# A change to a kernel

A Trainium2 kernel in raw Bass. Each change is traced through the code before it is run; then its result is given, and at the end why.

## The inputs

The reference program's inputs, by name, type and shape:

~~~text
L0_attn_x: float32 [4, 512, 128]
L0_attn_Wq: float32 [128, 128]
L0_attn_bq: float32 [128]
L0_attn_Wk: float32 [2, 128, 128]
L0_attn_bk: float32 [2, 128]
L0_attn_Wv: float32 [2, 128, 128]
L0_attn_bv: float32 [2, 128]
L0_attn_Wo: float32 [128, 128]
L0_attn_bo: float32 [128]
L0_attn_ln_g: float32 [128]
L0_attn_ln_b: float32 [128]
L0_ffn_gate_w: float32 [32, 128]
L0_ffn_gate_bias: float32 [32]
L0_ffn_expert_gate: float32 [32, 64, 128]
L0_ffn_expert_up: float32 [32, 64, 128]
L0_ffn_expert_down: float32 [32, 128, 64]
L0_ffn_shared_gate: float32 [128, 128]
L0_ffn_shared_up: float32 [128, 128]
L0_ffn_shared_down: float32 [128, 128]
L1_attn_W_up: float32 [128, 128]
L1_attn_W_v: float32 [128, 128]
L1_attn_W_proj: float32 [128, 128]
L1_attn_identity: float32 [128]
L1_attn_W_scan_raw: float32 [128, 128]
L1_ffn_gate_w: float32 [8, 128]
L1_ffn_gate_b: float32 [8]
L1_ffn_w1: float32 [8, 128, 512]
L1_ffn_b1: float32 [8, 512]
L1_ffn_w2: float32 [8, 512, 128]
L1_ffn_b2: float32 [8, 128]
~~~

## The kernel

This version passes the check below. Parts that the changes do not touch are left out, as marked.

~~~python
from contextlib import ExitStack
import numpy as np
import concourse.bass as bass
from concourse import mybir
F32 = mybir.dt.float32
BF16 = mybir.dt.bfloat16
F32R = mybir.dt.float32r
ALU = mybir.AluOpType
ACT = mybir.ActivationFunctionType
AX_X = mybir.AxisListType.X
P = 128
B, N = 4, 512
TB = N // P
NT = B * TB
E0, I0 = 32, 64
PAIRS = E0 * I0 // P
GROUPS, GE = 4, 8
TOP0 = 8
E1, H1 = 8, 512
HC = H1 // P
HEADS, HD = 16, 8
LANES, LD = 4, 32
LEVELS = 9
PAD = N // 2
LN_EPS = 1e-5
RMS_EPS = 1e-8
# ... lines 27 to 33 stand in the diff
         (4.15415638, -3.08875796, 0.578332236), (3.85835916, -2.88082531, 0.554631634),
         (3.0495984, -2.2849888, 0.487060827), (2.11205594, -1.49383647, 0.400102503),
         (1.87838366, -1.2537545, 0.375375648), (1.87500002, -1.25000002, 0.375000005)]
POLAR_PER_BATCH = len(POLAR) // B
POLAR_AT = 5
BQ, LN_G, LN_B, IDENTITY, BK = 0, 1, 2, 3, 4
N_COLS = 6
BV, BO = 0, 2 * P
N_ROWS = 3 * P
UNITS = PAIRS + 1
RING = 3
def item(n):
    return B + n
def downs(n):
    return n // PAIRS * UNITS + 1 + n % PAIRS + 1
def after(engine, semaphore, value):
    if not isinstance(value, int) or value > 0:
        engine.wait_ge(semaphore, value)
def build(nc, x_d, cols_d, rows_d, gate0_bias_d, gate1_bias_d, attn_w_d, gate0_d, wg_d, wu_d, wd_d,
          scan_raw_d, l1_w_d, gate1_d, w1_d, b1_d, w2_d, b2_d, out_d):
    ctx = ExitStack()
    with ctx:
        def sb(name, shape, dt=F32):
            return ctx.enter_context(nc.sbuf_tensor(name, shape, dt))
        def sem(name):
            return ctx.enter_context(nc.semaphore(name))
        shared = sb("shared", [P, SHARED])
        used = {0: 0, 1: 0}
        def carve(layer, shape):
            size = int(np.prod(shape[1:]))
            v = shared[:, used[layer]:used[layer] + size]
            used[layer] += size
            assert used[layer] <= SHARED
            dims = "abcdef"[:len(shape) - 1]
            if len(dims) > 1:
                v = v.rearrange(f"p ({' '.join(dims)}) -> p {' '.join(dims)}", **dict(zip(dims, shape[1:])))
            return v
        bank = [ctx.enter_context(nc.psum_tensor(f"bank{k}", [P, 512], F32)) for k in range(8)]
        G, U, GB, AT, Y, MISC = (0, 1), (2, 3), 4, 5, 6, 7
        cols = sb("cols", [P, N_COLS])
        rows = sb("rows", [P, N_ROWS])
        gate0_bias = sb("gate0_bias", [P, E0])
        gate1_bias = sb("gate1_bias", [P, E1])
        gate0_w = sb("gate0_w", [P, E0])
# ... lines 78 to 86 stand in the diff
        ones = sb("ones", [P, P])
        inv_lane = sb("inv_lane", [P, TB, LANES])
# ... lines 89 to 96 stand in the diff
        ln_rstd = sb("ln_rstd", [P, NT])
        ln_log = sb("ln_log", [P, 3 * NT + 1])
        at_stats = sb("at_stats", [P, TB, 6])
        at_mv = sb("at_mv", [P, TB, 2])
        at_var = sb("at_var", [P, TB])
        at_rstd = sb("at_rstd", [P, TB])
        attn_w = carve(0, [P, 6, P])
# ... lines 104 to 109 stand in the diff
        xnT_lo = sb("xnT_lo", [P, B * N], F32R)
        mark = used[0]
        xn = carve(0, [P, NT, P + 1])
        used[0] = mark
        qT = carve(0, [P, B * N])
        used[0] = mark + NT * (P + 1)
# ... lines 116 to 144 left out
        h0 = carve(0, [P, RING, N])
# ... lines 146 to 149 left out
        gate0_rest = carve(0, [P, TB, E0])
        gate0_rest2 = carve(0, [P, TB, E0])
        gate0_parts = carve(0, [P, NT * 3 * E0 // 2]).bitcast(BF16).rearrange("p (t a e) -> p t a e", t=NT, a=3)
# ... lines 153 to 159 stand in the diff
        polar_ai = carve(0, [P, len(POLAR), P])
        polar_ab = carve(0, [P, P])
        polar_b = carve(0, [P, P])
# ... lines 163 to 165 left out
        polar_r = sb("polar_r", [P, 1])
        logits1 = sb("logits1", [P, NT, E1])
        lmax = sb("lmax", [P, NT])
# ... lines 169 to 176 stand in the diff
        v_last = carve(1, [P, 2, TB, LD])
        smax = sb("smax", [P, 2, TB, LANES])
        ssub = carve(1, [P, 2, TB, LANES, LANES])
        sexp = carve(1, [P, 2, TB, LANES, LANES])
        ssum = sb("ssum", [P, 2, TB, LANES])
        mark = used[1]
        used[1] += 2048
        ecmp = carve(1, [P, NT, E1, E1])
        lsub = carve(1, [P, NT, E1])
        lexp = carve(1, [P, NT, E1])
        erank = carve(1, [P, NT, E1])
        emask = carve(1, [P, NT, E1])
        probs1 = carve(1, [P, NT, E1])
        used[1] = mark
# ... lines 191 to 199 left out
        mark = used[1]
        gate1T = carve(1, [P, B * N])[0:E1]
        used[1] = mark
        hT = carve(1, [P, HC, N])
# ... lines 204 to 210 stand in the diff
        def s(name):
            if name not in S:
# ... lines 213 to 228 stand in the diff
            "v1_cp qv_done yp_mm gl1_done o_mul o_done route1_step acc_done acc_zero ecmp_zero "
        ).split():
            s(name)
# ... lines 232 to 235 left out
        def _(sp):
            xv = x_d.rearrange("b (j p) c -> p b j c", p=P)
            for b in range(B):
                sp.dma_start(x[:, b * TB:(b + 1) * TB, :], xv[:, b]).then_inc(s(f"ld_x{b}"), 16)
            sp.dma_start(gate0_w[:], gate0_d).then_inc(s("ld_gate0"), 16)
            sp.dma_start(gate0_bias[:], gate0_bias_d.partition_broadcast(P)).then_inc(s("ld_gate0"), 16)
            sp.dma_start(wg[:, 0], wg_d[:, 0]).then_inc(s("ld_first"), 16)
            sp.dma_start(wu[:, 0], wu_d[:, 0]).then_inc(s("ld_first"), 16)
            sp.dma_start(polar_x[:], scan_raw_d).then_inc(s("ld_scan"), 16)
            sp.dma_start(wg[:, 1:5], wg_d[:, 1:5]).then_inc(s("ld_next"), 16)
# ... lines 246 to 252 stand in the diff
            sp.dma_start(l1_w[:], l1_w_d).then_inc(s("ld_l1"), 16)
# ... lines 254 to 269 stand in the diff
                sp.dma_start(ov[:, b], x[:, b * TB:(b + 1) * TB, :]).then_inc(s("st_out"), 16)
            sp.wait_ge(s("st_out"), 16 * B)
        @block.gpsimd
        def _(pool):
            g = nc.gpsimd
            cdone = s("const")
            g.memset(ones[:], 1.0).then_inc(cdone, 1)
# ... lines 277 to 288 left out
            for part in range(3):
                v = pair_sel[part * E0:(part + 1) * E0]
                pool.wait_ge(sel, part + 1)
# ... lines 292 to 294 left out
            g.tensor_copy(pair_row[:], pair_sel[:].unsqueeze(2).broadcast_to([3 * E0, E0, I0])).then_inc(sel, 1)
            hm = head_mask[:].rearrange("p (h d) -> p h d", h=HEADS)
            g.memset(head_mask[:], 1.0 / (N * N)).then_inc(s("masks"), 1)
            pool.wait_ge(s("masks"), 1)
            g.affine_select(out=hm, in_=hm, compare_op=ALU.is_ge, fill=0.0, base=0,
                            pattern=[[-HD, HEADS], [0, HD]], channel_multiplier=1).then_inc(s("masks"), 1)
            pool.wait_ge(s("masks"), 2)
            g.affine_select(out=hm, in_=hm, compare_op=ALU.is_ge, fill=0.0, base=HD - 1,
                            pattern=[[HD, HEADS], [0, HD]], channel_multiplier=-1).then_inc(s("masks"), 1)
            def split_weights(m, w, units, n):
                g.tensor_copy(wgu_hi[:, m, units], w[:, units]).then_inc(s("w_hi_done"), 1)
                pool.wait_ge(s("w_hi_done"), n + 1)
                g.tensor_tensor(wgu_lo[:, m, units], w[:, units], wgu_hi[:, m, units], ALU.subtract).then_inc(s("w_lo_done"), 1)
            def token_rest(b):
                pool.wait_ge(s("xnT_hi_cp"), b + 1)
                part = slice(b * N, (b + 1) * N)
                g.tensor_tensor(xnT_lo[:, part], xnT[:, part], xnT_hi[:, part], ALU.subtract).then_inc(s("xnT_lo_done"), 1)
            pool.wait_ge(s("ld_first"), 16 * 2)
# ... lines 313 to 316 left out
            pool.wait_ge(s("ld_next"), 16 * 2)
            split_weights(0, wg, slice(1, 5), 2)
            split_weights(1, wu, slice(1, 5), 3)
            token_rest(2)
            token_rest(3)
            pool.wait_ge(s("ld_wg"), 16)
            split_weights(0, wg, slice(5, UNITS), 4)
            pool.wait_ge(s("ld_wu"), 16)
            split_weights(1, wu, slice(5, UNITS), 5)
# ... lines 326 to 334 stand in the diff
                g.tensor_tensor(masked_head[:], heads[:, 0], head_mask[:], ALU.mult).then_inc(s("masks"), 1)
                pool.wait_ge(s("masks"), 3 + b + 1)
                after(pool, s("at_mm"), 2 * b)
                g.tensor_tensor(state_o[:, 0:P], masked_head[:], heads[:, 1], ALU.mult).then_inc(s("state_done"), 1)
            def add_to_x(b):
                pool.wait_ge(s("sg_done"), b + 1)
                xb = x[:, b * TB:(b + 1) * TB].rearrange("p j c -> p (j c)")
                g.tensor_tensor(xb, xb, sg[:], ALU.add).then_inc(s("x1_done"), 1)
            def normalise1(b):
                pool.wait_ge(s("l1_pow"), 2 * b + 2)
                after(pool, s("x1T_mm"), b)
                for j in range(TB):
                    t = b * TB + j
                    last = g.tensor_scalar(xn1[:, j], x[:, t], ln_mv[:, t, 0:1], ln_rstd[:, t:t + 1], ALU.subtract, ALU.mult)
                last.then_inc(s("l1_norm"), 1)
            def attention_tokens(b):
                pool.wait_ge(s("at_pow"), 2 * b + 2)
                for j in range(TB):
                    g.tensor_scalar(s_raw[:, j], at_o[:, j, P:2 * P], at_rstd[:, j:j + 1], 1.0,
                                    ALU.mult, ALU.mult).then_inc(s("s_mul"), 1)
                pool.wait_ge(s("s_mul"), TB * (b + 1))
                pool.wait_ge(s("woc_done"), 2)
# ... lines 357 to 377 stand in the diff
                                x_tok[:, b, :, (LANES - 1) * LD:].unsqueeze(2).broadcast_to([P, TB, LANES, LD]),
                                ALU.mult).then_inc(s("last_prod"), 1)
            def last_mix(k, b):
                pool.wait_ge(s("sexp_done"), k + 1)
                pool.wait_ge(s("v_cp"), k + 1)
                g.tensor_tensor(mix[:, b % 2, :, :, LANES - 1],
                                sexp[:, b % 2, :, :, LANES - 1].unsqueeze(3).broadcast_to([P, TB, LANES, LD]),
                                v_last[:, b % 2].unsqueeze(2).broadcast_to([P, TB, LANES, LD]),
                                ALU.mult).then_inc(s("last_mix"), 1)
            def halve_mix(k, b):
                pool.wait_ge(s("mix_done"), k + 1)
                pool.wait_ge(s("last_mix"), k + 1)
                g.tensor_tensor(mix2[:, b % 2].rearrange("p j l m d -> p (j l) (m d)"),
                                mix[:, b % 2, :, :, 0:2].rearrange("p j l m d -> p (j l) (m d)"),
                                mix[:, b % 2, :, :, 2:4].rearrange("p j l m d -> p (j l) (m d)"),
                                ALU.add).then_inc(s("mix2_done"), 1)
            def rms_factor(k, b):
                pool.wait_ge(s("zrs_done"), k + 1)
                g.tensor_tensor(z_r[:, b % 2], z_rs[:, b % 2], inv_lane[:], ALU.mult).then_inc(s("zr_done"), 1)
            def scale_z(k, b):
                pool.wait_ge(s("zr_done"), k + 1)
                g.tensor_tensor(zn[:].rearrange("p j (l d) -> p j l d", l=LANES),
                                z[:, b % 2].rearrange("p j (l d) -> p j l d", l=LANES),
                                z_r[:, b % 2].unsqueeze(3).broadcast_to([P, TB, LANES, LD]), ALU.mult).then_inc(s("zn_done"), 1)
            def new_state(k, b):
                pool.wait_ge(s("zn_done"), k + 1)
                g.tensor_tensor(x_tok[:, b], zn[:], left_tok[:, b], ALU.add).then_inc(s("xtok_done"), 1)
            def slot(k, b, this=True, before=True, before2=True, ahead=True):
                if before:
                    halve_mix(k - 1, (b - 1) % B)
                if before2:
                    rms_factor(k - 2, (b - 2) % B)
                    scale_z(k - 2, (b - 2) % B)
                    new_state(k - 2, (b - 2) % B)
                if ahead:
                    sum_inputs(k + 1, (b + 1) % B)
                    last_product(k + 1, (b + 1) % B)
                if this:
                    last_mix(k, b)
# ... lines 417 to 427 stand in the diff
            slot(top * B + 2, 2)
            slot(top * B + 3, 3, ahead=False)
            slot(top * B + 4, 0, this=False, ahead=False)
            slot(top * B + 5, 1, this=False, before=False, ahead=False)
        @block.tensor
        def _(pe):
            def mm(out, lhsT, rhs, start=True, stop=True):
                return nc.tensor.matmul(out, lhsT, rhs, start=start, stop=stop)
            def tr(out, in_, idm=None):
                return nc.tensor.transpose(out, in_, ident[:] if idm is None else idm)
            pe.wait_ge(s("const"), IDENT_READY)
            def tokens_to_channels0(b):
# ... lines 440 to 443 left out
                last.then_inc(s("xnT_mm"), 1)
            def router_logits0(b):
                pe.wait_ge(s("xnT_cp"), b + 1)
                for t in range(b * TB, (b + 1) * TB):
                    last = mm(bank[AT][:, t * E0:(t + 1) * E0], xnT[:, t * P:(t + 1) * P], gate0_w[:])
                last.then_inc(s("logit_mm"), 1)
            def token_sums(b):
                if b == 1:
                    pe.wait_ge(s("sig_done"), 1)
# ... lines 453 to 456 left out
            def gate_up(i, u, b):
                tokens = slice(b * N, (b + 1) * N)
                for m, out, free in ((0, bank[G[i % 2]], "silu_done"), (1, bank[U[i % 2]], "gu_done")):
# ... lines 460 to 462 left out
                    mm(out[:], wgu_lo[:, m, u], xnT_hi[:, tokens], False, True).then_inc(s(("g_mm", "u_mm")[m]), 1)
            def shared_unit(b):
                pe.wait_ge(s("xnT_lo_done"), b + 1)
# ... lines 466 to 468 left out
            pe.wait_ge(s("ld_gate0"), 16 * 2)
# ... lines 470 to 472 left out
            pe.wait_ge(s("w_lo_done"), 2)
# ... lines 474 to 479 left out
            pe.wait_ge(s("xnT_hi_cp"), 3)
            mm(bank[GB][:, 0:1], ones[:], polar_col[:]).then_inc(s("polar_sum_mm"), 1)
            pe.wait_ge(s("const"), CONSTS)
            for b in range(B):
                token_sums(b)
            pe.wait_ge(s("wog_done"), 1)
            pe.wait_ge(s("gram_cp"), 3)
            mm(bank[Y][:, 0:P], ones[:], wo_g[:])
            mm(bank[Y][:, P:2 * P], cols[:, LN_B:LN_B + 1].broadcast_to([P, P]), attn_w[:, 5]).then_inc(s("wo_mm"), 1)
            def queries(b):
                pe.wait_ge(s("polar_sum_cp"), 1)
                pe.wait_ge(s("xnT_hi_cp"), B)
                after(pe, s("q_cp"), b - 1)
                mm(bank[(GB, MISC)[b % 2]][:], attn_w[:, 0], xnT[:, b * N:(b + 1) * N]).then_inc(s("q_mm"), 1)
            pe.wait_ge(s("wfold"), 1)
# ... lines 495 to 509 left out
            def down(n):
# ... lines 511 to 576 left out
            def scan_input(b, k):
                pe.wait_ge(s("x1T_cp"), b + 1)
# ... lines 579 to 581 left out
                last.then_inc(s("uptok_mm"), 1)
            def extras(b, p):
# ... lines 584 to 602 left out
                elif p == 15 and b > 0:
                    pe.wait_ge(s("ld_l1"), LD_L1)
# ... lines 605 to 608 left out
            pe.wait_ge(s("w_lo_done"), 4)
# ... lines 610 to 614 left out
            pe.wait_ge(s("sel_done"), 5)
            for b in range(B):
                for p in range(PAIRS):
                    n = b * PAIRS + p
                    if n == 4:
                        pe.wait_ge(s("w_lo_done"), 6)
# ... lines 621 to 630 left out
            def router_logits():
                for t in range(NT):
                    last = mm(bank[7][:, t * E1:(t + 1) * E1], xnT[:, t * P:(t + 1) * P], gate1_w[:])
                last.then_inc(s("log1_mm"), 1)
            def gated_biases():
                pe.wait_ge(s("ffn_acc"), E1 * B * TB)
                for b in range(B):
                    for j in range(TB):
                        last = tr(bank[FREE[b]][0:E1, j * P:(j + 1) * P], gate1[:, b * TB + j])
                    last.then_inc(s("g1T_mm"), 1)
                for b in range(B):
                    pe.wait_ge(s("g1T_cp"), b + 1)
                    for j in range(TB):
# ... lines 644 to 674 stand in the diff
                    pe.wait_ge(s("ffn_relu"), (n + 1) * HC)
                    if blk == 0:
                        pe.wait_ge(s("ld_w2"), e * 16 + 16)
                    after(pe, s("ffn_acc"), n * TB)
# ... lines 679 to 715 stand in the diff
            slot((LEVELS - 1) * B + 2, 2)
            slot((LEVELS - 1) * B + 3, 3, ahead=False)
            pe.wait_ge(s("ffn_acc"), E1 * B * TB)
            pe.wait_ge(s("acc_done"), B)
            for b in range(B):
                mm(bank[FREE[b]][:], l1_w[:, 1], xnT[:, b * N:(b + 1) * N]).then_inc(s("v1_mm"), 1)
            pe.wait_ge(s("v_cp"), LEVELS * B)
            pe.wait_ge(s("mix_done"), LEVELS * B)
            pe.wait_ge(s("prod_done"), LEVELS * B)
            def final_state(b):
                pe.wait_ge(s("xtok_done"), LEVELS * B + b + 1)
# ... lines 727 to 740 left out
        def _(act):
# ... lines 742 to 746 left out
            def norm_roots(var, done, b, which):
                act.wait_ge(s(var), b + 1)
                part = slice(b * TB, (b + 1) * TB)
                root(ln_rstd[:, part], ln_var[:, part], ln_log[:, which * NT + b * TB:which * NT + (b + 1) * TB], done, b)
            a.preload_act_table_set(EXP_LN)
            def channels_out0(b):
                act.wait_ge(s("xnT_mm"), b + 1)
                k = (GB, MISC)[b % 2]
                a.copy(xnT[:, b * N:(b + 1) * N], bank[k][:]).then_inc(s("xnT_cp"), 1)
                a.copy(xnT_hi[:, b * N:(b + 1) * N], bank[k][:]).then_inc(s("xnT_hi_cp"), 1)
            def token_sums_out(b):
                act.wait_ge(s("gram_mm"), b + 1)
                a.copy(gram[:, b], bank[(Y, AT)[b % 2]][:, 0:P + 1]).then_inc(s("gram_cp"), 1)
# ... lines 760 to 766 left out
            act.wait_ge(s("ld_scan"), 16)
            a.activation(polar_sq[:], polar_x[:], ACT.Square, accum_out=polar_col[:]).then_inc(s("polar_sq_done"), 1)
            channels_out0(3)
            act.wait_ge(s("logit_mm"), B)
            a.activation(exp0[:].rearrange("p t e -> p (t e)"), bank[AT][:], ACT.Exp, scale=-1.0).then_inc(s("sig_done"), 1)
            act.wait_ge(s("polar_sum_mm"), 1)
            a.copy(polar_sum[:], bank[GB][:, 0:1]).then_inc(s("polar_sum_cp"), 1)
# ... lines 774 to 784 left out
            for b in range(B):
                act.wait_ge(s("q_mm"), b + 1)
                a.activation(qT[:, b * N:(b + 1) * N], bank[(GB, MISC)[b % 2]][:], ACT.Identity,
                             bias=cols[:, BQ:BQ + 1]).then_inc(s("q_cp"), 1)
# ... lines 789 to 792 left out
            def turned_state_out(b):
                act.wait_ge(s("stT_mm"), b + 1)
                a.copy(stateT[:], bank[AT][:, 0:P]).then_inc(s("stT_cp"), 1)
            def state_output_out(b):
                act.wait_ge(s("so_mm"), b + 1)
                a.copy(state_o[:, P:2 * P], bank[AT][:, 0:P]).then_inc(s("so_cp"), 1)
            def attended_out(b, half):
                act.wait_ge(s("at_mm"), 2 * b + half + 1)
                after(act, s("s_mul"), TB * b)
                a.copy(at_o[:, 2 * half:2 * half + 2].rearrange("p j c -> p (j c)"), bank[AT][:]).then_inc(s("at_cp"), 1)
            def attention_roots(b):
                act.wait_ge(s("at_var_done"), b + 1)
                after(act, s("s_mul"), TB * b)
                root(at_rstd[:], at_var[:], ln_log[:, NT:NT + TB], "at_pow", b)
# ... lines 807 to 812 stand in the diff
            def extras(b, p):
                if p == 2 and b > 0:
# ... lines 815 to 834 left out
            def gates_out0(b):
                act.wait_ge(s("g0T_mm"), b + 1)
                a.copy(gate0T[:, b * N:(b + 1) * N], bank[MISC if b == 0 else AT][:].bitcast(BF16)[0:3 * E0, 0:N]).then_inc(s("g0T_cp"), 1)
# ... lines 838 to 842 left out
            for b in range(B):
                for p in range(PAIRS):
                    n = b * PAIRS + p
                    if n >= 2:
                        silu_gate(item(n))
# ... lines 848 to 850 left out
            def router_exp():
                act.wait_ge(s("lsub_done"), 1)
                a.activation(lexp[:], lsub[:], ACT.Exp).then_inc(s("lexp_done"), 1)
            def gates_out():
# ... lines 855 to 869 stand in the diff
            def expo(k, b):
                act.wait_ge(s("ssub_done"), k + 1)
# ... lines 872 to 882 left out
                a.activation(z_rs[:, b % 2], z_ln[:, b % 2], ACT.Exp, scale=-0.5).then_inc(s("zrs_done"), 1)
            def relu(e, blk, c):
# ... lines 885 to 893 stand in the diff
                    left_out(k + 1, (b + 1) % B)
                if this:
                    expo(k, b)
                if before:
                    square(k - 1, (b - 1) % B)
                if then:
                    then()
                if up:
                    if up[1] == 0:
                        a.copy(b1_now[:], b1[:, bass.ds(up[0], 1)].rearrange("p e c -> p (e c)")).then_inc(s("b1_now_done"), 1)
                        act.wait_ge(s("b1_now_done"), up[0] + 1)
                    relu(*up, 0)
# ... lines 906 to 911 stand in the diff
                    if up[1] == 0:
                        act.wait_ge(s("gate1_done"), 1)
                        after(act, s("ffn_acc"), up[0] * (B * TB))
                        a.copy(gate1_now[:], gate1[:, :, bass.ds(up[0], 1)].rearrange("p t e -> p (t e)")).then_inc(s("gate_now_done"), 1)
# ... lines 916 to 940 stand in the diff
        @block.vector
        def _(dve):
            v = nc.vector
            tt, ts, stt = v.tensor_tensor, v.tensor_scalar, v.scalar_tensor_tensor
            def layer_norm(b, stat, var):
# ... lines 946 to 954 left out
                ts(ln_var[:, t0:t0 + TB], ln_mv[:, t0:t0 + TB, 1], LN_EPS, None, ALU.add).then_inc(s(var), 1)
# ... lines 956 to 968 left out
            dve.wait_ge(s("const"), CONSTS)
            dve.wait_ge(s("ld_attn"), LD_ATTN)
            tt(attn_w[:, 0:5], attn_w[:, 0:5], ident[:].unsqueeze(1).broadcast_to([P, 5, P]), ALU.add).then_inc(s("wfold"), 1)
            ts(wo_g[:], attn_w[:, 5], cols[:, LN_G:LN_G + 1], None, ALU.mult).then_inc(s("wog_done"), 1)
            def shared_hidden(b):
                dve.wait_ge(s("silu_done"), b + 1)
                dve.wait_ge(s("u_mm"), b + 1)
                tt(h_shared[:, b], silu_g[:, b % 2], bank[U[b % 2]][:], ALU.mult).then_inc(s("gu_done"), 1)
            STEPS = 20
            def route_groups(b):
                step, n, tiles = s("route0_step"), STEPS * b, slice(b * TB, (b + 1) * TB)
                dve.wait_ge(s("sig_done"), 1)
                ts(exp0_1[:], exp0[:, tiles], 1.0, None, ALU.add).then_inc(step, 1)
# ... lines 982 to 984 left out
                tt(choice[:], scores0[:], gate0_bias[:].unsqueeze(1).broadcast_to([P, TB, E0]), ALU.add).then_inc(step, 1)
# ... lines 986 to 990 left out
            def route_masks(b):
                step, n = s("route0_step"), STEPS * b
                dve.wait_ge(step, n + 4)
                tt(gscore[:], top8[:, :, :, 0], top8[:, :, :, 1], ALU.add).then_inc(step, 1)
# ... lines 995 to 1003 left out
                v.tensor_reduce(grank[:], gcmp[:], AX_X, ALU.add).then_inc(step, 1)
# ... lines 1005 to 1148 left out
            def routing1():
# ... lines 1150 to 1173 left out
                tt(probs1[:], lexp[:], lrec[:].unsqueeze(2).broadcast_to([P, NT, E1]), ALU.mult).then_inc(s("route1_step"), 1)
                dve.wait_ge(s("route1_step"), 7)
                dve.wait_ge(s("route1_step"), 5)
                tt(gate1[:], probs1[:], emask[:], ALU.mult).then_inc(s("gate1_done"), 1)
            def products(k, b):
                dve.wait_ge(s("left_tok_cp"), k + 1)
                left = bank[1][:].rearrange("p (j l d) -> p j l d", j=TB, l=LANES).unsqueeze(3)
                right = x_tok[:, b].rearrange("p j (m d) -> p j m d", m=LANES)[:, :, 0:LANES - 1].unsqueeze(2)
                tt(prod[:, b % 2, :, :, 0:LANES - 1], left.broadcast_to([P, TB, LANES, LANES - 1, LD]),
                   right.broadcast_to([P, TB, LANES, LANES - 1, LD]), ALU.mult).then_inc(s("prod_done"), 1)
            def add_lanes(k, b):
                dve.wait_ge(s("mix2_done"), k + 1)
                m = mix2[:, b % 2].rearrange("p j l m d -> p (j l) m d")
                tt(z[:, b % 2].rearrange("p j (l d) -> p (j l) d", l=LANES), m[:, :, 0], m[:, :, 1],
                   ALU.add).then_inc(s("z_done"), 1)
            def scores(k, b):
                dve.wait_ge(s("prod_done"), k + 1)
                dve.wait_ge(s("last_prod"), k + 1)
                v.tensor_reduce(score[:, b % 2], prod[:, b % 2], AX_X, ALU.add).then_inc(s("score_done"), 1)
# ... lines 1193 to 1195 left out
            def softmax_shift(k, b):
                dve.wait_ge(s("smax_done"), k + 1)
                tt(ssub[:, b % 2], score[:, b % 2], smax[:, b % 2].unsqueeze(3).broadcast_to([P, TB, LANES, LANES]),
                   ALU.subtract).then_inc(s("ssub_done"), 1)
            def square_sum(k, b):
                dve.wait_ge(s("zsq_done"), 2 * k + 2)
                v.tensor_reduce(z_ms[:, b % 2], z_sq[:, b % 2], AX_X, ALU.add).then_inc(s("zms_done"), 1)
            def exp_sum(k, b):
                dve.wait_ge(s("sexp_done"), k + 1)
                v.tensor_reduce(ssum[:, b % 2], sexp[:, b % 2], AX_X, ALU.add).then_inc(s("ssum_done"), 1)
            def mix_values(k, b):
                dve.wait_ge(s("v_cp"), k + 1)
                values = bank[2][:].rearrange("p (j m d) -> p j m d", j=TB, m=LANES)[:, :, 0:LANES - 1].unsqueeze(2)
                tt(mix[:, b % 2, :, :, 0:LANES - 1],
                   sexp[:, b % 2, :, :, 0:LANES - 1].unsqueeze(4).broadcast_to([P, TB, LANES, LANES - 1, LD]),
                   values.broadcast_to([P, TB, LANES, LANES - 1, LD]), ALU.mult).then_inc(s("mix_done"), 1)
# ... lines 1212 to 1214 left out
            def expert_sum(e, blk, tiles):
                dve.wait_ge(s("ffn_down"), e * B + blk + 1)
                for j in tiles:
                    t = blk * TB + j
                    stt(acc[:, t], bank[7][:, j * P:(j + 1) * P], gate1_now[:, t:t + 1], acc[:, t],
                        ALU.mult, ALU.add).then_inc(s("ffn_acc"), 1)
            def slot(k, b, this=True, before=True, summed=None):
                prev = (k - 1, (b - 1) % B)
                if this:
                    products(k, b)
                if this:
                    scores(k, b)
                if before:
                    add_lanes(*prev)
                if summed:
                    expert_gates(*summed)
                if this:
                    score_max(k, b)
                if summed:
                    expert_sum(*summed, range(0, 1))
                if this:
                    softmax_shift(k, b)
                if summed:
                    expert_sum(*summed, range(1, TB))
                if before:
                    square_sum(*prev)
                if this:
                    exp_sum(k, b)
                if this:
                    mix_values(k, b)
            slot(0, 0, before=False)
            routing1()
            dve.wait_ge(s("gate1_done"), 1)
            dve.wait_ge(s("acc_zero"), 1)
            with dve.Fori(0, LEVELS - 1) as lev:
                for j in range(B):
                    slot(lev * B + (j + 1), (j + 1) % B, summed=(lev, j))
            for k in range(1, B):
                slot((LEVELS - 1) * B + k, k)
                if k == 2:
                    dve.wait_ge(s("ffn_acc"), E1 * B * TB)
                    for b in range(B):
                        dve.wait_ge(s("acc_mm"), b + 1)
                        ab = acc[:, b * TB:(b + 1) * TB].rearrange("p j c -> p (j c)")
                        tt(ab, ab, bank[FREE[b]][:], ALU.add).then_inc(s("acc_done"), 1)
            def gate_state(b):
                dve.wait_ge(s("v1_cp"), b + 1)
                dve.wait_ge(s("qT_mm"), b + 1)
                tt(qvT[:, b], sumT[:, b], bank[b][:], ALU.mult).then_inc(s("qv_done"), 1)
# ... lines 1264 to 1266 left out
            def output(b):
# ... lines 1268 to 1270 left out
                tt(gb, bank[b][:], gb, ALU.mult).then_inc(s("o_mul"), 1)
                dve.wait_ge(s("o_mul"), b + 1)
                xb = x[:, b * TB:(b + 1) * TB].rearrange("p j c -> p (j c)")
                tt(xb, xb, gb, ALU.add).then_inc(s("o_done"), 1)
# ... lines 1275 to 1280 left out
def kernel(**inputs):
    import numpy as np
    import concourse.bacc as bacc
    from concourse.bass_utils import run_bass_kernel_spmd as run
    w = {k: np.asarray(v) for k, v in inputs.items()}
    swap = lambda m: np.swapaxes(m, -1, -2)
    def experts_in(shared, experts):
        rows = np.concatenate([shared, experts.reshape(E0 * I0, P)]).reshape(PAIRS + 1, P, P)
        return rows.transpose(2, 0, 1)
    down = np.concatenate([swap(w["L0_ffn_shared_down"])[None],
                           swap(w["L0_ffn_expert_down"]).reshape(PAIRS, P, P)])
# ... lines 1292 to 1298 stand in the diff
        "gate0": swap(w["L0_ffn_gate_w"]),
        "wg": experts_in(w["L0_ffn_shared_gate"], w["L0_ffn_expert_gate"]),
        "wu": experts_in(w["L0_ffn_shared_up"], w["L0_ffn_expert_up"]),
        "wd": down.transpose(1, 0, 2),
        "scan_raw": w["L1_attn_W_scan_raw"],
        "l1_w": np.stack([swap(w["L1_attn_W_up"]), swap(w["L1_attn_W_v"]), swap(w["L1_attn_W_proj"])], 1),
        "gate1": swap(w["L1_ffn_gate_w"]),
        "w1": w["L1_ffn_w1"].reshape(E1, P, HC, P),
        "b1": w["L1_ffn_b1"].reshape(E1, HC, P).transpose(2, 0, 1),
        "w2": w["L1_ffn_w2"].reshape(E1, HC, P, P).transpose(2, 0, 1, 3),
# ... lines 1309 to 1319 left out
~~~

## The check

Each version is built for the chip and then run in the instruction-level simulator with its race detector on. The run must end, and the outputs must be finite and agree with the reference within bounds. A version can fail by a data race, a semaphore race, a deadlock, NaN or inf, wrong values, a read of memory that it has not written, or a refusal by the build. The simulator fills memory that was never written with NaN and refuses most reads of bytes that still belong to an earlier tile.

## Change 1, to the kernel above

~~~diff
--- before.py
+++ after.py
@@ -27,7 +27,7 @@
 ROUTED = 2.5
 FAR = -2.0 ** 127
 EXP_LN = "natural_log_exp_and_others"
-SHARED = 24448
+SHARED = 23500
 POLAR = [(8.51425808, -25.281576, 18.7673094), (4.2570752, -3.16016629, 0.586476766),
          (4.25682787, -3.15999522, 0.586457253), (4.25577537, -3.15926721, 0.586374211),
          (4.25130191, -3.15617245, 0.586021201), (4.23238747, -3.14307812, 0.584527605),
@@ -78,9 +78,8 @@
         polar_x = sb("polar_x", [P, P])
         l1_w = sb("l1_w", [P, 3, P])
         gate1_w = sb("gate1_w", [P, E1])
-        w1 = sb("w1", [P, HC, P])
         b1 = sb("b1", [P, E1, HC])
-        w2 = sb("w2", [P, HC, P])
+        w2 = sb("w2", [P, 2, HC, P])
         b2 = sb("b2", [E1, P])
         ident = sb("ident", [P, P])
         ident_bf = sb("ident_bf", [P, P], BF16)
@@ -89,8 +88,8 @@
         x = sb("x", [P, NT, P])
         xnT = sb("xnT", [P, B * N])
         xn1 = sb("xn1", [P, TB, P])
-        x_tok = sb("x_tok", [P, B, TB, P])
-        xT = sb("xT", [P, B, PAD + N])
+        state_ext = sb("state_ext", [P, B, TB + 1, P])
+        x_tok = state_ext[:, :, 1:]
         ln_stats = sb("ln_stats", [P, NT, 6])
         ln_mv = sb("ln_mv", [P, NT, 2])
         ln_var = sb("ln_var", [P, NT])
@@ -104,6 +103,7 @@
         wg = carve(0, [P, PAIRS + 1, P])
         wu = carve(0, [P, PAIRS + 1, P])
         wd = carve(0, [P, PAIRS + 1, P])
+        w1 = shared[:, 6 * P:6 * P + E1 * HC * P].rearrange("p (e u m h) -> p e u m h", e=E1, u=HC // 2, m=2)
         wgu_hi = sb("wgu_hi", [P, 2, PAIRS + 1, P], F32R)
         wgu_lo = sb("wgu_lo", [P, 2, PAIRS + 1, P], F32R)
         xnT_hi = sb("xnT_hi", [P, B * N], F32R)
@@ -153,7 +153,7 @@
         gate0T = sb("gate0T", [3 * E0, B * N], BF16)
         silu_g = carve(0, [P, 2, N])
         silu_gu = carve(0, [P, 2, N])
-        h_shared = xT[:, :, PAD:]
+        h_shared = sb("h_shared", [P, B, N])
         gl0T = carve(0, [P, N])
         sg = carve(0, [P, N])
         polar_gx = carve(0, [P, 2 * P])
@@ -169,8 +169,11 @@
         lsum = sb("lsum", [P, NT])
         lrec = sb("lrec", [P, NT])
         gate1 = sb("gate1", [P, NT, E1])
-        left_tok = carve(1, [P, B, TB, P])
-        leftT = carve(1, [P, B, N])
+        left_tok = sb("left_tok", [P, B, TB, P])
+        mark = used[1]
+        sum_tok = carve(1, [P, 2, TB, P])
+        used[1] = mark
+        qvT = carve(1, [P, B, N])
         sumT = carve(1, [P, B, N])
         prod = carve(1, [P, 2, TB, LANES, LANES, LD])
         score = bank[6][:, 0:2 * TB * LANES * LANES].rearrange("p (a j l m) -> p a j l m", a=2, j=TB, l=LANES)
@@ -204,7 +207,6 @@
         b1_now = sb("b1_now", [P, HC])
         gate1_now = sb("gate1_now", [P, NT])
         acc = carve(1, [P, NT, P])
-        qvT = leftT
         UP = (3, 4, 5, 3)
         FREE = (3, 4, 5, 7)
         S = {}
@@ -213,16 +215,16 @@
                 S[name] = sem(name)
             return S[name]
         for name in (
-            "ld_x0 ld_x1 ld_x2 ld_x3 ld_w1_0 ld_w1_1 ld_w1_2 ld_w1_3 ld_scan ld_gate0 ld_first ld_next ld_attn ld_l1 "
+            "ld_x0 ld_x1 ld_x2 ld_x3 ld_w1 ld_scan ld_gate0 ld_first ld_next ld_attn ld_l1 "
             "ld_wg ld_wu ld_wd ld_w2 st_out const sel_done masks "
             "polar_sq_done polar_sum_mm polar_sum_cp polar_r_done polar_x0 ln_stat ln_var_done ln_pow ln_norm "
-            "xnT_mm xnT_cp xnT_hi_cp xnT_lo_done w_hi_done w_lo_done logit_mm sig_done wfold wog_done wo_mm "
+            "xnT_mm xnT_cp xnT_hi_cp xnT_lo_done w_hi_done w_lo_done w1_hi_done w1_lo_done x1hi_cp x1lo_done logit_mm sig_done wfold wog_done wo_mm "
             "woc_done gram_mm gram_cp q_mm q_cp route0_step parts_done g0T_mm g0T_cp "
             "g_mm u_mm gb_mm silu_done gu_done h0_done dn_mm y0_silu y0T_mm sg_done x1_done "
             "m1_mm m1_done st_mm st_done head_mul state_done stT_mm stT_cp so_mm so_cp at_mm at_cp at_stat at_var_done "
             "at_pow s_mul s_done polar_ai_done polar_a_mm polar_gx_cp polar_ab_done polar_a2_mm polar_b_done "
             "polar_x_mm polar_x_cp l1_stat l1_var l1_pow l1_norm x1T_mm x1T_cp log1_mm log1_cp lsub_done "
-            "lexp_done gate1_done g1T_mm g1T_cp acc_mm uptok_mm pad_done state_mm xT_cp leftT_cp left_mm "
+            "lexp_done gate1_done g1T_mm g1T_cp acc_mm uptok_mm ld_identity ld_left state_mm sumT_cp "
             "left_tok_cp sum_done prod_done last_prod score_done smax_done ssub_done sexp_done ssum_done v_mm "
             "v_cp mix_done last_mix mix2_done z_done zsq_done zms_done zln_done zrs_done "
             "zr_done zn_done xtok_done ffn_up ffn_relu ffn_down ffn_acc qT_mm b1_now_done gate_now_done v1_mm "
@@ -246,7 +248,7 @@
             sp.dma_start(wu[:, 1:5], wu_d[:, 1:5]).then_inc(s("ld_next"), 16)
             sp.dma_start(attn_w[:], attn_w_d).then_inc(s("ld_attn"), 16)
             sp.dma_start(cols[:], cols_d).then_inc(s("ld_attn"), 16)
-            sp.dma_start(rows[:], rows_d.partition_broadcast(P)).then_inc(s("ld_attn"), 16)
+            sp.dma_start(rows[:], rows_d[0:N_ROWS].partition_broadcast(P)).then_inc(s("ld_attn"), 16)
             sp.dma_start(wg[:, 5:], wg_d[:, 5:]).then_inc(s("ld_wg"), 16)
             sp.dma_start(wu[:, 5:], wu_d[:, 5:]).then_inc(s("ld_wu"), 16)
             sp.dma_start(wd[:], wd_d).then_inc(s("ld_wd"), 16)
@@ -254,16 +256,29 @@
             sp.dma_start(gate1_w[:], gate1_d).then_inc(s("ld_l1"), 16)
             sp.dma_start(gate1_bias[:], gate1_bias_d.partition_broadcast(P)).then_inc(s("ld_l1"), 16)
             sp.dma_start(b1[:], b1_d).then_inc(s("ld_l1"), 16)
+            for b in range(B):
+                sp.dma_start(state_ext[:, b, 0], rows_d[3 * P:4 * P].partition_broadcast(P)).then_inc(s("ld_identity"), 16)
             sp.dma_start(b2[:], b2_d).then_inc(s("ld_l1"), 16)
-            for c in range(HC):
-                sp.dma_start(w1[:, c], w1_d[0, :, c]).then_inc(s(f"ld_w1_{c}"), 16)
-            sp.dma_start(w2[:], w2_d[:, 0]).then_inc(s("ld_w2"), 16)
-            with sp.Fori(0, E1 - 1) as e:
-                for c in range(HC):
-                    sp.wait_ge(s("ffn_up"), e * (B * HC) + (B - 1) * HC + c + 1)
-                    sp.dma_start(w1[:, c], w1_d[bass.ds(e + 1, 1), :, c].rearrange("e p h -> (e p) h")).then_inc(s(f"ld_w1_{c}"), 16)
-                sp.wait_ge(s("ffn_down"), (e + 1) * B)
-                sp.dma_start(w2[:], w2_d[:, bass.ds(e + 1, 1)].rearrange("p e c o -> p (e c) o")).then_inc(s("ld_w2"), 16)
+            sp.dma_start(w2[:, 0], w2_d[:, 0]).then_inc(s("ld_w2"), 16)
+            sp.wait_ge(s("w_lo_done"), 6)
+            sp.dma_start(w1, w1_d.rearrange("e p (u m) h -> p e u m h", m=2)).then_inc(s("ld_w1"), 16)
+            def shift(k):
+                b, d = k % B, 1 << k // B
+                sp.wait_ge(s("xtok_done"), k + 1)
+                if d < P:
+                    sp.dma_start(left_tok[d:P, b], state_ext[0:P - d, b, 1:TB + 1]).then_inc(s("ld_left"), 16)
+                    sp.dma_start(left_tok[0:d, b], state_ext[P - d:P, b, 0:TB]).then_inc(s("ld_left"), 16)
+                else:
+                    j = d // P
+                    sp.dma_start(left_tok[:, b, 0:j], state_ext[:, b, 0:1].broadcast_to([P, j, P])).then_inc(s("ld_left"), 16)
+                    sp.dma_start(left_tok[:, b, j:TB], state_ext[:, b, 1:TB + 1 - j]).then_inc(s("ld_left"), 16)
+            sp.wait_ge(s("ld_identity"), 16 * B)
+            for k in range(LEVELS * B):
+                shift(k)
+                e, blk = divmod(k, B)
+                if blk == 3 and e < E1 - 1:
+                    after(sp, s("ffn_down"), e * B)
+                    sp.dma_start(w2[:, (e + 1) % 2], w2_d[:, e + 1]).then_inc(s("ld_w2"), 16)
             ov = out_d.rearrange("b (j p) c -> p b j c", p=P)
             for b in range(B):
                 sp.wait_ge(s("o_done"), b + 1)
@@ -326,9 +341,6 @@
             for k, abc in enumerate(POLAR):
                 g.tensor_scalar(polar_ai[:, k], ident[:], float(abc[0]), 1.0, ALU.mult, ALU.mult).then_inc(s("polar_ai_done"), 1)
             pool.wait_ge(s("ld_attn"), LD_ATTN)
-            for b in range(B):
-                g.tensor_scalar(xT[:, b, 0:PAD], ones[:, 0:1].broadcast_to([P, PAD]), cols[:, IDENTITY:IDENTITY + 1], 1.0,
-                                ALU.mult, ALU.mult).then_inc(s("pad_done"), 1)
             def state_product(b):
                 pool.wait_ge(s("head_mul"), 2 * b + 2)
                 pool.wait_ge(s("masks"), 3)
@@ -357,21 +369,41 @@
                 after(pool, s("sg_done"), b)
                 g.tensor_tensor(s_tok[:], s_raw[:], bo_row[:].unsqueeze(1).broadcast_to([P, TB, P]),
                                 ALU.add).then_inc(s("s_done"), 1)
+            def token_rest1(b):
+                pool.wait_ge(s("x1hi_cp"), b + 1)
+                part = slice(b * N, (b + 1) * N)
+                g.tensor_tensor(xnT_lo[:, part], xnT[:, part], xnT_hi[:, part], ALU.subtract).then_inc(s("x1lo_done"), 1)
+            def split_expert(e):
+                if e > 0:
+                    pool.wait_ge(s("u_mm"), item((B - 1) * PAIRS + 2 * e) + 1)
+                units = slice(2 * e, 2 * e + 2)
+                raw = w1[:, e].rearrange("p u m h -> p m u h")
+                g.tensor_copy(wgu_hi[:, :, units], raw).then_inc(s("w1_hi_done"), 1)
+                pool.wait_ge(s("w1_hi_done"), e + 1)
+                g.tensor_tensor(wgu_lo[:, :, units], raw, wgu_hi[:, :, units], ALU.subtract).then_inc(s("w1_lo_done"), 1)
             for b in range(B):
                 state_product(b)
+                if b > 1:
+                    token_rest1(b - 2)
                 if b > 0:
                     add_to_x(b - 1)
                     normalise1(b - 1)
                 attention_tokens(b)
+            token_rest1(B - 2)
+            pool.wait_ge(s("ld_w1"), 16)
+            pool.wait_ge(s("u_mm"), item((B - 1) * PAIRS) + 1)
+            for e in range(E1):
+                split_expert(e)
             pool.wait_ge(s("x1_done"), B)
             g.memset(ecmp[:], 0.0).then_inc(s("ecmp_zero"), 1)
             g.memset(acc[:], 0.0).then_inc(s("acc_zero"), 1)
             def sum_inputs(k, b):
-                pool.wait_ge(s("leftT_cp"), k + 1)
-                g.tensor_tensor(sumT[:, b], leftT[:, b], xT[:, b, PAD:PAD + N],
-                                ALU.add).then_inc(s("sum_done"), 1)
+                pool.wait_ge(s("ld_left"), 32 * (k + 1))
+                pool.wait_ge(s("xtok_done"), k + 1)
+                after(pool, s("state_mm"), k - 1)
+                g.tensor_tensor(sum_tok[:, b % 2], left_tok[:, b], x_tok[:, b], ALU.add).then_inc(s("sum_done"), 1)
             def last_product(k, b):
-                pool.wait_ge(s("left_tok_cp"), k + 1)
+                pool.wait_ge(s("ld_left"), 32 * (k + 1))
                 pool.wait_ge(s("xtok_done"), k + 1)
                 g.tensor_tensor(prod[:, b % 2, :, :, LANES - 1],
                                 left_tok[:, b].rearrange("p j (l d) -> p j l d", l=LANES),
@@ -417,11 +449,12 @@
             def level(lev, first=False):
                 for j in range(B):
                     slot(lev * B + (j + 1), (j + 1) % B, before2=not (first and j == 0))
+            token_rest1(B - 1)
             sum_inputs(0, 0)
             last_product(0, 0)
             slot(0, 0, before=False, before2=False)
             level(0, first=True)
-            with pool.Fori(1, LEVELS - 1) as lev:
+            for lev in range(1, LEVELS - 1):
                 level(lev)
             top = LEVELS - 1
             slot(top * B + 1, 1)
@@ -644,31 +677,30 @@
                         t = b * TB + j
                         last = mm(bank[FREE[b]][:, j * P:(j + 1) * P], gate1T[:, t * P:(t + 1) * P], b2[:])
                     last.then_inc(s("acc_mm"), 1)
-            def state_channels(k, b):
-                pe.wait_ge(s("xtok_done"), k + 1)
-                after(pe, s("xT_cp"), k)
-                for j in range(TB):
-                    last = tr(bank[0][:, j * P:(j + 1) * P], x_tok[:, b, j])
+            def sum_channels(k, b):
+                pe.wait_ge(s("sum_done"), k + 1)
+                after(pe, s("sumT_cp"), k)
+                for j in range(TB):
+                    last = tr(bank[0][:, j * P:(j + 1) * P], sum_tok[:, b % 2, j])
                 last.then_inc(s("state_mm"), 1)
-            def left_tokens(k, b):
-                pe.wait_ge(s("leftT_cp"), k + 1)
-                after(pe, s("prod_done"), k)
-                for j in range(TB):
-                    last = tr(bank[1][:, j * P:(j + 1) * P], leftT[:, b, j * P:(j + 1) * P])
-                last.then_inc(s("left_mm"), 1)
             def values(k, b):
-                pe.wait_ge(s("sum_done"), k + 1)
+                pe.wait_ge(s("sumT_cp"), k + 1)
                 after(pe, s("v_cp"), k)
                 after(pe, s("mix_done"), k)
                 for j in range(TB):
                     last = mm(bank[2][:, j * P:(j + 1) * P], sumT[:, b, j * P:(j + 1) * P], polar_x[:])
                 last.then_inc(s("v_mm"), 1)
             def expert_up(e, blk, c):
-                if blk == 0:
-                    pe.wait_ge(s(f"ld_w1_{c}"), e * 16 + 16)
+                if c == 0:
+                    pe.wait_ge(s("x1lo_done"), blk + 1)
+                    pe.wait_ge(s("w1_lo_done"), e + 1)
                 if c == HC - 1:
                     pe.wait_ge(s("ffn_relu"), (e * B + blk) * HC + 1)
-                mm(bank[UP[c]][:], w1[:, c], xnT[:, blk * N:(blk + 1) * N]).then_inc(s("ffn_up"), 1)
+                u, m = 2 * e + c // 2, c % 2
+                tokens = slice(blk * N, (blk + 1) * N)
+                mm(bank[UP[c]][:], wgu_hi[:, m, u], xnT_lo[:, tokens], True, False)
+                mm(bank[UP[c]][:], wgu_hi[:, m, u], xnT_hi[:, tokens], False, False)
+                mm(bank[UP[c]][:], wgu_lo[:, m, u], xnT_hi[:, tokens], False, True).then_inc(s("ffn_up"), 1)
             def expert_down(e, blk, tiles):
                 n = e * B + blk
                 if 0 in tiles:
@@ -679,37 +711,35 @@
                 for j in tiles:
                     for c in range(HC):
                         last = mm(bank[7][:, j * P:(j + 1) * P], hT[:, c, j * P:(j + 1) * P],
-                                  w2[:, c], c == 0, c == HC - 1)
+                                  w2[:, e % 2, c], c == 0, c == HC - 1)
                 if TB - 1 in tiles:
                     last.then_inc(s("ffn_down"), 1)
             def slot(k, b, this=True, ahead=True, up=None, down=None, then=None):
-                if ahead:
-                    state_channels(k + 1, (b + 1) % B)
                 if this:
                     values(k, b)
                 if down:
-                    expert_down(*down, range(0, TB // 2))
-                if ahead:
-                    left_tokens(k + 1, (b + 1) % B)
-                if down:
-                    expert_down(*down, range(TB // 2, TB))
+                    expert_down(*down, range(TB))
                 if then:
                     then()
                 if up:
-                    for c in range(HC):
-                        expert_up(*up, c)
+                    expert_up(*up, 0)
+                    expert_up(*up, 1)
+                if ahead:
+                    sum_channels(k + 1, (b + 1) % B)
+                if up:
+                    expert_up(*up, 2)
+                    expert_up(*up, 3)
             def level(lev, last=False):
                 for j in range(B):
                     up = (lev, j + 1) if j < B - 1 else None if last else (lev + 1, 0)
                     slot(lev * B + (j + 1), (j + 1) % B, up=up, down=(lev, j))
-            state_channels(0, 0)
             silu_y_tokens(B - 1)
             tokens_to_channels(B - 1, GB)
-            left_tokens(0, 0)
             scan_input(B - 1, AT)
+            sum_channels(0, 0)
             router_logits()
             slot(0, 0, up=(0, 0))
-            with pe.Fori(0, LEVELS - 2) as lev:
+            for lev in range(LEVELS - 2):
                 level(lev)
             level(LEVELS - 2, last=True)
             slot((LEVELS - 1) * B + 1, 1, then=gated_biases)
@@ -807,6 +837,8 @@
             def channels_out(b, k):
                 act.wait_ge(s("x1T_mm"), b + 1)
                 a.copy(xnT[:, b * N:(b + 1) * N], bank[k][:]).then_inc(s("x1T_cp"), 1)
+                act.wait_ge(s("x1T_cp"), b + 1)
+                a.copy(xnT_hi[:, b * N:(b + 1) * N], xnT[:, b * N:(b + 1) * N]).then_inc(s("x1hi_cp"), 1)
             def scan_input_out(b, k):
                 act.wait_ge(s("uptok_mm"), b + 1)
                 a.copy(x_tok[:, b].rearrange("p j c -> p (j c)"), bank[k][:]).then_inc(s("xtok_done"), 1)
@@ -855,15 +887,13 @@
                 for b in range(B):
                     act.wait_ge(s("g1T_mm"), b + 1)
                     a.copy(gate1T[:, b * N:(b + 1) * N], bank[FREE[b]][0:E1, :]).then_inc(s("g1T_cp"), 1)
-            act.wait_ge(s("pad_done"), B)
-            def state_in(k, b, lev):
+            def sum_in(k, b):
                 act.wait_ge(s("state_mm"), k + 1)
-                a.copy(xT[:, b, PAD:PAD + N], bank[0][:]).then_inc(s("xT_cp"), 1)
-                act.wait_ge(s("xT_cp"), k + 1)
-                a.copy(leftT[:, b], xT[:, b, bass.ds(PAD - (1 << lev), N)]).then_inc(s("leftT_cp"), 1)
+                a.copy(sumT[:, b], bank[0][:]).then_inc(s("sumT_cp"), 1)
             def left_out(k, b):
-                act.wait_ge(s("left_mm"), k + 1)
-                a.copy(left_tok[:, b].rearrange("p j c -> p (j c)"), bank[1][:]).then_inc(s("left_tok_cp"), 1)
+                act.wait_ge(s("ld_left"), 32 * (k + 1))
+                after(act, s("prod_done"), k)
+                a.copy(bank[1][:], left_tok[:, b].rearrange("p j c -> p (j c)")).then_inc(s("left_tok_cp"), 1)
             def values_out(k, b):
                 act.wait_ge(s("v_mm"), k + 1)
                 a.copy(v_last[:, b % 2], bank[2][:].rearrange("p (j c) -> p j c", j=TB)[:, :, (LANES - 1) * LD:]).then_inc(s("v_cp"), 1)
@@ -885,9 +915,7 @@
                 act.wait_ge(s("ffn_up"), (e * B + blk) * HC + c + 1)
                 after(act, s("ffn_down"), e * B + blk)
                 a.activation(hT[:, c], bank[UP[c]][:], ACT.Relu, bias=b1_now[:, c:c + 1]).then_inc(s("ffn_relu"), 1)
-            def slot(k, b, lev_next, this=True, before=True, ahead=True, up=None, then=None):
-                if ahead:
-                    state_in(k + 1, (b + 1) % B, lev_next)
+            def slot(k, b, this=True, before=True, ahead=True, up=None, then=None):
                 if this:
                     values_out(k, b)
                 if ahead:
@@ -906,6 +934,8 @@
                     relu(*up, 1)
                 if before:
                     rsqrt(k - 1, (b - 1) % B)
+                if ahead:
+                    sum_in(k + 1, (b + 1) % B)
                 if up:
                     relu(*up, 2)
                     relu(*up, 3)
@@ -916,25 +946,25 @@
             def level(lev, last=False):
                 for j in range(B):
                     up = (lev, j + 1) if j < B - 1 else None if last else (lev + 1, 0)
-                    slot(lev * B + (j + 1), (j + 1) % B, lev if j < 2 else lev + 1, up=up)
+                    slot(lev * B + (j + 1), (j + 1) % B, up=up)
             act.wait_ge(s("x1_done"), B)
-            state_in(0, 0, 0)
             norm_roots("l1_var", "l1_pow", B - 1, 2)
             channels_out(B - 1, GB)
+            scan_input_out(B - 1, AT)
             left_out(0, 0)
-            scan_input_out(B - 1, AT)
-            slot(0, 0, 0, before=False, up=(0, 0), then=router_exp)
-            with act.Fori(0, LEVELS - 2) as lev:
+            sum_in(0, 0)
+            slot(0, 0, before=False, up=(0, 0), then=router_exp)
+            for lev in range(LEVELS - 2):
                 level(lev)
             level(LEVELS - 2, last=True)
             top = LEVELS - 1
-            slot(top * B + 1, 1, top, then=gates_out)
-            slot(top * B + 2, 2, top)
-            slot(top * B + 3, 3, top, ahead=False)
+            slot(top * B + 1, 1, then=gates_out)
+            slot(top * B + 2, 2)
+            slot(top * B + 3, 3, ahead=False)
             for b in range(B):
                 act.wait_ge(s("v1_mm"), b + 1)
                 a.copy(sumT[:, b], bank[FREE[b]][:]).then_inc(s("v1_cp"), 1)
-            slot(top * B + 4, 0, top, this=False, ahead=False)
+            slot(top * B + 4, 0, this=False, ahead=False)
             for b in range(B):
                 act.wait_ge(s("acc_done"), b + 1)
                 a.activation(acc[:, b * TB:(b + 1) * TB], acc[:, b * TB:(b + 1) * TB], ACT.Silu).then_inc(s("gl1_done"), 1)
@@ -1292,7 +1322,7 @@
     arrays = {
         "x": w["L0_attn_x"],
         "cols": np.stack([w["L0_attn_bq"], w["L0_attn_ln_g"], w["L0_attn_ln_b"], w["L1_attn_identity"], *w["L0_attn_bk"]], 1),
-        "rows": np.concatenate([w["L0_attn_bv"].reshape(-1), w["L0_attn_bo"]]),
+        "rows": np.concatenate([w["L0_attn_bv"].reshape(-1), w["L0_attn_bo"], w["L1_attn_identity"]]),
         "gate0_bias": w["L0_ffn_gate_bias"],
         "gate1_bias": w["L1_ffn_gate_b"],
         "attn_w": np.stack([w["L0_attn_Wq"], *w["L0_attn_Wk"], *w["L0_attn_Wv"], w["L0_attn_Wo"]], 1),
~~~

### Trace

1. The diff in its order:
 - `SHARED` goes from 24448 to 23500 floats.
 - `w1` becomes a view of `shared`. `w2` gains two slots. `xT` goes. `state_ext` holds `x_tok` plus an identity tile per batch.
 - `h_shared` and `left_tok` become own tensors. `sum_tok` aliases `qvT` in layer 1.
 - Semaphores: `ld_w1`, `ld_left`, `ld_identity`, `w1_hi_done`, `w1_lo_done`, `x1hi_cp`, `x1lo_done`, `sumT_cp` are new.
 - SP: one `w1` DMA, the `shift(k)` DMAs into `left_tok`, alternating `w2` slots.
 - Pool: the pad goes; `token_rest1` and `split_expert` come; `sum_inputs` works on tokens.
 - PE: `sum_channels` replaces two transposes; three split matmuls per `expert_up`.
 - ACT: `xnT_hi` copy, `sum_in`, and `left_out` writing bank 1.
 - `rows` gains the identity vector.

2. Space. Per partition in floats: `w1` −512, `w2` +512, `xT` −3072, `state_ext` against the old `x_tok` +512, `h_shared` +2048, `left_tok` +2048, `SHARED` −948. The net is +588 floats, 2352 bytes. The total cannot be formed from the printed lines. The assertion in `carve` depends on omitted carves as well.

3. Position of `w1`. `attn_w` takes floats 0 to 768, `wg` 768 to 2944, `wu` 2944 to 5120. `w1` is 768 to 4864, inside `wg` and `wu`. Can the load overwrite unsplit weights? SP has `wait_ge(s("w_lo_done"), 6)`, and the split calls number n = 0 to 5, each low part following its high part. All six reads are over, so this closes.

4. `split_expert` writing `wgu_hi`/`wgu_lo` units 2e and 2e+1 while PE reads them. Unit p+1 belongs to pair p, so unit 2e+1 is pair 2e. The wait is `u_mm >= item(48 + 2e) + 1`: 53 for e=0, 55 for e=1, 67 for e=7, of 68 in all. `u_mm` rides the last matmul of that unit, and MATMULs complete in program order, so the units are free.

5. `token_rest1` order. `token_rest1(0)` stands at b=2, after `normalise1(0)` at b=1; `token_rest1(2)` follows `normalise1(2)`. `token_rest1(3)` stands after the splits and needs `x1hi_cp` 4. `channels_out(3)` on ACT waits on nothing the pool issues after the splits. No cycle appears.

6. Left shift contents. For d < P, token j·P+p with p < d needs tile j−1, partition p+P−d, which is `state_ext[P-d:P, b, 0:TB]`, slot 0 being identity. For d = 128 and 256, j is 1 and 2, and identity fills the first tiles. `ld_identity` is awaited at 64, the total of its four DMAs. The values are right.

7. Reuse of `left_tok`. `shift(k)` waits `xtok_done >= k+1`. For k ≥ 4 that is after `new_state(k-4)`, the last pool reader, and the product chain covers ACT's copy to bank 1. Bank 1 itself is protected by `after(act, s("prod_done"), k)`. Closed.

8. The semaphore of those DMAs. Each k issues two DMAs with +16 on the single `ld_left`, and consumers wait `32 * (k + 1)`. Can increments of a later k help meet an earlier wait? Between `shift(0)` and `shift(1)` SP waits only `xtok_done >= 2`. The first four `xtok_done` increments come from ACT's `scan_input_out`, which needs `uptok_mm` and nothing of `ld_left`. In ACT's order `scan_input_out(B - 1, AT)` even precedes `left_out(0, 0)`. So `xtok_done` can be 4 before any `ld_left` wait is passed, and shifts 0 to 3, eight DMAs, may be in flight together. ACT's first wait is 32, as are pool's in `sum_inputs(0, 0)` and `last_product(0, 0)`. The Trainium skill (DMA: Bandwidth & Descriptors) states that completion is not FIFO per issuing engine, and that with two in-flight DMAs on one semaphore a wait can pass before the earlier one landed. HWDGE also posts 16−k at once: for d=1, the 127-partition piece uses few engines, so most of its 16 arrives without data. Shift 1's increments can lift `ld_left` to 32 while shift 0 is unfinished. Nothing closes this.

9. The same question for `ld_w2`. `w2[:, 0]` is loaded first; at k=3, `after(sp, s("ffn_down"), 0)` issues no wait, and `w2[:, 1]` follows with +16. PE waits `ld_w2 >= 16` for e=0. SP never awaits the first load, and `xtok_done >= 4` does not depend on it, so both loads may be in flight. The old code waited `ffn_down >= (e + 1) * B` before the next load and had no such overlap. At k=7 the wait is `ffn_down >= 4`, which implies load 0 was awaited but not load 1. A second instance of the fault.

10. Comparison with other shared counters. `ld_first`, `ld_gate0` and `st_out` are awaited at sums that need all DMAs issued up to then; the old `w1` chunks had a semaphore each. `ld_left` is the departure.

11. Layer 1 over `w1`. If nothing omitted carves layer 1 earlier, `qvT` is 0 to 2048, `sumT` 2048 to 4096, `prod` 4096 to 8192. Experts 6 and 7 of `w1` lie at 3840 to 4864, under `prod` slot 0. Pool reads them in `split_expert`; DVE writes there in `products(0, 0)`, behind `left_tok_cp` alone. ACT's chain to it (`x1_done`, `x1T_mm`, `uptok_mm`, `ld_left`) shows no printed wait on `w1_lo_done`. This may also be unordered, though omitted DVE lines could bear on it. `sumT` and `sum_tok` are behind pool's own later `sum_done`, so those close.

12. Remaining places. `sum_tok` slot reuse is held by `after(pool, s("state_mm"), k - 1)`; bank 0 by `sumT_cp`; `sumT[:, b]` by the level chain. The F32R copies feed matmuls as those of layer 0 do, with writers before the reads.

13. Weighing. Step 8 is reached at ACT's first `ld_left` wait, before DVE's first `products`, so it precedes step 11. It follows from the wait structure on every schedule, since the increments of several shifts are unordered with the wait for 32. The likely first report is a semaphore race on `ld_left` (or `ld_w2`); a data race over `prod` and `w1` is the next candidate.

Verdict before the run: it fails with a semaphore race (chance of passing: 8 in 100).

### Result

The version failed with a semaphore race.

~~~text
SemaphoreRace: Activation (I-4275) waits for semaphore $204 ld_left >= 32, which can be met by SP (I-83) (incremented it to 16), SP (I-84) (incremented it to 32) and also by SP (I-89) (incremented it to 80), SP (I-90) (incremented it to 96): on hardware the wait may pass after either.
~~~

## Trying a fix

Step 8: Activation's wait for 32 counts `shift(0)`, SP I-83 and I-84; I-89 and I-90 raise `ld_left` to 80 and 96, so are `shift(2)`. SP must await earlier counts before each shift, needing no new semaphore. Step 9's `ld_w2` and step 11's likely `prod` overlap are mended too.

~~~diff
--- before.py
+++ after.py
@@ -265,4 +265,5 @@
             def shift(k):
                 b, d = k % B, 1 << k // B
+                after(sp, s("ld_left"), 32 * k)
                 sp.wait_ge(s("xtok_done"), k + 1)
                 if d < P:
@@ -279,4 +280,5 @@
                 if blk == 3 and e < E1 - 1:
                     after(sp, s("ffn_down"), e * B)
+                    sp.wait_ge(s("ld_w2"), 16 * (e + 1))
                     sp.dma_start(w2[:, (e + 1) % 2], w2_d[:, e + 1]).then_inc(s("ld_w2"), 16)
             ov = out_d.rearrange("b (j p) c -> p b j c", p=P)
@@ -1273,4 +1275,5 @@
                 if this:
                     mix_values(k, b)
+            dve.wait_ge(s("w1_lo_done"), E1)
             slot(0, 0, before=False)
             routing1()
~~~

Each later `ld_left` or `ld_w2` increment now follows the increments that an earlier wait counts. The new SP waits name only DMAs already issued, so they add no cycle. The vector wait for 8 `w1_lo_done` increments puts `products(0, 0)` behind the splits, which need only layer 0 matmuls. No space or semaphore is added. The remaining risk is a layer 1 overlap or an ordering in left-out lines that the first report hid. Chance of passing: 72 in 100.

The patched version failed with a data race.

~~~text
RaceCondition: Single-core race (core 0)
WRITE(shared) without proper synchronization with prior op READ(shared) which is Pool instruction #113, but this WRITE is only synchronized with Pool instructions through #112.
Prior Instruction I-452 :  PL TensorTensor wait:S[w1_hi_done]>=8 out=[dt.float32r@wgu_lo_set+1792:[[4352, 128], [2176, 2], [1, 256]]] in=[dt.float32@shared_set+4352:[[23500, 128], [128, 2], [256, 2], [1, 128]], dt.float32r@wgu_hi_set+1792:[[4352, 128], [2176, 2], [1, 256]]] op=AluOpType.subtract  update:S[w1_lo_done]++1
Current Instruction I-463 :  PL TensorTensor wait:S[xtok_done]>=1 out=[dt.float32@shared_set+4192:[[23500, 128], [128, 16], [1, 32]]] in=[dt.float32@left_tok_set:[[2048, 128], [1, 512]], dt.float32@state_ext_set+224:[[2560, 128], [128, 4], [0, 4], [1, 32]]] op=AluOpType.mult  update:S[last_prod]++1
~~~

### A second try, on top of the first

The semaphore report is gone; a data race that it hid now shows, on the Pool side of step 11's overlap, where the first patch guarded only the vector engine. Prior I-452 is the last `split_expert`, with `w1_hi_done` at 8, reading `w1` from float 4352 to 4864. Current I-463 is `last_product(0, 0)`, writing lane 3 of `prod` slot 0 from 4192, that is 4096 plus 96. Pool has observed its own instructions only through #112; the read is #113, whose `w1_lo_done` increment Pool never awaits. Queue order alone does not count as synchronization here. The change put `w1` under `prod` without that wait. Pool must await all 8 increments after the splits, which also covers `sum_tok` slot 1, over expert 0's part of `w1`.

~~~diff
--- before.py
+++ after.py
@@ -397,4 +397,5 @@
             for e in range(E1):
                 split_expert(e)
+            pool.wait_ge(s("w1_lo_done"), E1)
             pool.wait_ge(s("x1_done"), B)
             g.memset(ecmp[:], 0.0).then_inc(s("ecmp_zero"), 1)
~~~

The wait for 8 covers #113, so every later Pool write over `w1`, in `prod` or `sum_tok`, is ordered; the vector wait remains for `products(0, 0)`. Pool has already issued all eight splits, so no cycle arises and no space is added. The run reached only the start of the scan, so a later overlap between layer 1 and left-out layer 0 buffers, or a wrong value, may still show. Chance of passing: 77 in 100.

The patched version passed the check.

The passing run confirms that awaiting expert 7's split removes the Pool race, and the patched version (not run on a chip) no longer draws the `ld_left` report. It does not prove that the `ld_w2` or vector wait is needed, which no run tested alone. Awaiting each shift keeps the shifts of two batches from being in flight together. "SP must await earlier counts": a semaphore for each batch would also keep the counts apart, since `shift(k + 4)` waits for `new_state(k)`. "which need only layer 0 matmuls": the splits also need `ld_w1`.

## Why change 1 failed

A wait for a count of DMA increments is safe from an uncounted DMA increment only if that increment is ordered after the wait or after the counted increments; shift 2's were ordered after neither. The Trainium skill (DMA: Bandwidth & Descriptors) says why this matters: completion is not FIFO per issuer, and in-flight DMAs sharing a semaphore let a wait pass early. On HWDGE a transfer confined to one engine, as 127 partitions are, has 15 of its 16 counted at once. A chip could therefore copy `left_tok` before its data has landed (not run). Before the change Activation filled `left_tok` itself, one copy per `left_tok_cp`.

The second report rests on another rule: between two compute instructions of Pool the check orders a write after an earlier read only through a wait or an explicit drain that covers the read's completion. By the Trainium skill (GPSIMD Engine Reference) a Q7 core starts its share of an instruction once it has finished its share of the one before, and both instructions of the report give each core the same 16 partitions; the Pool wait may therefore satisfy only the check. `w1` used to be a tensor of its own, so no scan buffer could lie over it.

The trace in hindsight. The forecast was right, and step 8 decided it with the true cause.

Step 10, "`ld_left` is the departure": `ld_w2` departs too, as step 9 showed. Step 11, "Experts 6 and 7 of `w1` lie at 3840 to 4864, under `prod` slot 0": `prod` begins at 4096 on the step's own layout, so 3840 to 4096 lies under `sumT`. The second message bears that layout out. The step named only DVE's writes to `prod`; Pool's own `last_product` writes there too, and that is the race the run reported. "`sumT` and `sum_tok` are behind pool's own later `sum_done`": for `sum_tok`, which Pool itself writes, the order comes from its `w1_hi_done` waits instead.

The runs leave step 9 and DVE's side of step 11 unsettled. In the patched version SP awaits the earlier shifts before it issues the next on `ld_left` and the earlier loads before the next on `ld_w2`, and DVE and Pool await `w1_lo_done` at `E1` before their first writes to `prod`.

To carry over. When a change moves copies onto DMAs that share a counting semaphore, check whether a later DMA can be issued both before the earlier wait has passed and before the increments that this wait counts have all arrived; if so, a partial count from both can meet that wait. When a change lays one buffer over another, check each new writer against every earlier reader of those bytes, the same engine included.
